# A change to a kernel

A Trainium2 kernel in raw Bass. Each change is traced through the code before it is run; then its result is given, and at the end why.

## The inputs

The reference program's inputs, by name, type and shape:

~~~text
x: float32 [2, 1024, 256]
ctx_1024: float32 [2, 154, 256]
L0_xattn_Wq: float32 [256, 256]
L0_xattn_bq: float32 [256]
L0_xattn_Wk: float32 [256, 256]
L0_xattn_bk: float32 [256]
L0_xattn_Wv: float32 [256, 256]
L0_xattn_bv: float32 [256]
L0_xattn_Wo: float32 [256, 256]
L0_xattn_bo: float32 [256]
L0_ffn_wr: float32 [256, 8]
L0_ffn_br: float32 [8]
L0_ffn_w1: float32 [8, 256, 1024]
L0_ffn_b1: float32 [8, 1024]
L0_ffn_w2: float32 [8, 1024, 256]
L0_ffn_b2: float32 [8, 256]
L1_xattn_wq: float32 [256, 1024]
L1_xattn_wk: float32 [256, 1024]
L1_xattn_wv: float32 [256, 1024]
L1_xattn_wo: float32 [1024, 256]
L1_xattn_bo: float32 [256]
L1_xattn_w1: float32 [256, 1024]
L1_xattn_b1: float32 [1024]
L1_xattn_w2: float32 [1024, 256]
L1_xattn_b2: float32 [256]
L1_xattn_ln1_g: float32 [256]
L1_xattn_ln1_b: float32 [256]
L1_xattn_ln2_g: float32 [256]
L1_xattn_ln2_b: float32 [256]
L1_ffn_norm_weight: float32 [256]
L1_ffn_router_weight: float32 [16, 256]
L1_ffn_router_bias: float32 [16]
L1_ffn_fc1_weight: float32 [12, 1024, 256]
L1_ffn_fc1_bias: float32 [12, 1024]
L1_ffn_fc2_weight: float32 [12, 256, 1024]
L1_ffn_fc2_bias: float32 [12, 256]
L1_ffn_constant_vectors: float32 [2, 256]
~~~

## The kernel

This version passes the check below. Parts that the changes do not touch are left out, as marked.

~~~python
import math
from contextlib import ExitStack
import concourse.bass as bass
from concourse import mybir
F32 = mybir.dt.float32
I32 = mybir.dt.int32
U32 = mybir.dt.uint32
ACT = mybir.ActivationFunctionType
ALU = mybir.AluOpType
X_AXIS = mybir.AxisListType.X
P = 128
D = 256
KC = D // P
BATCH, SEQ, CTX = 2, 1024, 154
N = BATCH * SEQ
TILES = N // P
TPB = SEQ // P
# ... lines 18 to 20 left out
HALF_HEADS = P // HD0
# ... lines 22 to 24 left out
GW = GROUP * CTX
# ... lines 26 to 32 left out
E0, F = 8, 1024
FC = F // P
SLOT_TILES0 = N // P + E0
ROWS0 = SLOT_TILES0 * P
# ... lines 37 to 39 left out
E1, PLAIN = 16, 4
MLPS = E1 - PLAIN
# ... lines 42 to 47 stand in the diff
    ("bq0", (P, KC)), ("bk0", (P, KC)), ("bv0", (P, D)),
    ("bo0", (P, D)), ("vmask", (P, CHUNKS, 2)), ("headmask", (P, HALF_HEADS)),
    ("pairmask", (P, P)), ("g1", (P, KC)), ("be1", (P, KC)), ("g2", (P, KC)),
# ... lines 51 to 57 stand in the diff
             "before0", "tile_no", "base1"}
PLAIN_WIDTH = sum(math.prod(s[1:]) for n, s in SMALL if n not in BROADCAST)
SPREAD_WIDTH = sum(math.prod(s[1:]) for n, s in SMALL if n in BROADCAST)
class Own:
    def __init__(self, eng, sem):
        self.eng, self.sem, self.done, self.ahead = eng, sem, 0, 0
    def then(self, ins):
        ins.then_inc(self.sem, 1)
        self.done += 1
        self.eng.wait_ge(self.sem, self.ahead + self.done)
    def enter(self, i, first, per):
        self.base, self.per = self.done, per
        self.ahead = (i - first) * per
    def leave(self, turns):
        assert self.done - self.base == self.per, (self.done - self.base, self.per)
        self.done = self.base + turns * self.per
        self.ahead = 0
class Core:
    def __init__(self):
        self.count = 0
        self.in_use = []
    def stage_semaphore(self, name):
        self.count += 1
        sem = self.nc.alloc_semaphore(name=f"{name}_{self.count}")
# ... lines 82 to 87 left out
def at_least(eng, sem, value):
    if not isinstance(value, int) or value > 0:
        eng.wait_ge(sem, value)
def wide(ap2, shape, axis):
    return ap2.rearrange("p (e a) -> p e a" if axis == 2 else "p (a e) -> p a e", a=1).to_broadcast(shape)
def statistics(k, own, sums):
    nc = k.nc
    for t in range(TILES):
        last = nc.vector.bn_aggr(k.mv[:, t, :], k.stats[:, t, :])
    own.then(last)
    nc.vector.tensor_scalar(k.rstd[:, :], k.mv[:, :, 1], EPS, None, ALU.add).then_inc(sums, 1)
# ... lines 99 to 101 left out
def normalise_vector(k, dve, own, sums, powers, each=None, taken=False):
    if not taken:
        for t in range(TILES):
            last = k.nc.vector.bn_stats(k.stats[:, t, :], k.X[:, t, :])
        own.then(last)
    statistics(k, own, sums)
    dve.wait_ge(powers, 1)
    for t in range(TILES):
        last = apply_normalisation(k, t)
        if each is not None:
            last.then_inc(each, 1)
    return last
def inverse_roots(k, pool, sums, powers):
    pool.wait_ge(sums, 1)
    k.nc.gpsimd.tensor_tensor(k.rstd[:, :], k.rstd[:, :], k.half_neg[:, 0:TILES],
                              ALU.pow).then_inc(powers, 1)
def context_stage(k):
    nc = k.nc
    with ExitStack() as own_memory:
        def sb(name, shape, dt=F32):
            return own_memory.enter_context(nc.sbuf_tensor(name, shape, dt))
        def sem(name):
            return k.stage_semaphore(name)
# ... lines 125 to 136 left out
        dve_own = sem("dve_own")
        cleared, consts_set = sem("cleared"), sem("consts_set")
# ... lines 139 to 143 left out
        with nc.Block() as block:
            @block.sync
            def _(sp):
# ... lines 147 to 161 left out
                for b in range(BATCH):
                    for h in range(HALVES):
# ... lines 164 to 167 left out
                        if b == h == 0:
                            sp.wait_ge(cleared, 1)
                        sp.dma_start(v0_rows[0:ROWS - full * P, b, h, full, :],
                                     src[full * P:ROWS, :]).then_inc(v0_rows_in, 16)
                sp.dma_start(k.wq0[:, :, :], k.ap["wq0"]).then_inc(k.w0_in, 16)
# ... lines 173 to 184 stand in the diff
                act.dma_start(k.plain_pack[:, :], k.ap["plain_pack"]).then_inc(plain_in, 16)
                act.dma_start(k.spread_pack[:, :],
                              k.ap["spread_pack"].to_broadcast((P, SPREAD_WIDTH))).then_inc(spread_in, 16)
# ... lines 188 to 194 stand in the diff
                nc.gpsimd.tensor_tensor(crs[:, :, :], crs[:, :, :],
                                        k.half_neg[:, 0:4].rearrange("p (b j) -> p b j", b=2),
                                        ALU.pow).then_inc(ctx_roots, 1)
                pool.wait_ge(spread_in, 16)
                for q in range(4):
                    pool.wait_ge(x_kept, q + 1)
                    x = k.X[:, q * TILES // 4:(q + 1) * TILES // 4, :]
                    nc.gpsimd.tensor_tensor(x, x, wide(k.small["bo0"], (P, TILES // 4, D), 1),
                                            ALU.add).then_inc(xb, 1)
                pool.wait_ge(xb, 4)
            @block.tensor
            def _(pe):
# ... lines 207 to 231 left out
            def _(dve):
# ... lines 233 to 301 left out
def attention0_stage(k):
    nc = k.nc
    k.stage_begins()
    with ExitStack() as own_memory:
        def sb(name, shape, dt=F32):
            return own_memory.enter_context(nc.sbuf_tensor(name, shape, dt))
        def sem(name):
            return k.stage_semaphore(name)
# ... lines 310 to 319 left out
        turned = sem("turned")
# ... lines 321 to 329 left out
        dve_own = sem("dve_own")
# ... lines 331 to 334 left out
        with nc.Block() as block:
            @block.tensor
            def _(pe):
# ... lines 338 to 360 left out
                def turn(t, h):
                    pe.wait_ge(raised, 4 * t + 2 * h + 2)
                    for f, (c0, m) in enumerate(FILLS):
# ... lines 364 to 369 left out
                        last.then_inc(turned, 1)
# ... lines 371 to 429 left out
            def _(pool):
                def stage_in(t):
                    at_least(pool, x_turned, t)
                    nc.gpsimd.tensor_copy(xin[:, :], k.XN[:, t, :]).then_inc(x_in_ready, 1)
                k.clear_spent()
                stage_in(0)
                with pool.Fori(1, TILES) as t:
                    stage_in(t)
            @block.scalar
            def _(act):
                def raise_scores(t, h):
                    for g in (2 * h, 2 * h + 1):
                        act.wait_ge(shifted, 4 * t + g + 1)
                        part = k.probs[:, h, (g % 2) * GW:(g % 2 + 1) * GW]
                        nc.scalar.activation(part, part, ACT.Exp, scale=HD0 ** -0.5).then_inc(raised, 1)
                def keep_turned(t, h):
                    at_least(act, summed, 2 * t + h - 1)
                    for f, (c0, m) in enumerate(FILLS):
                        act.wait_ge(turned, 2 * NF * t + NF * h + f + 1)
# ... lines 449 to 471 left out
            def _(dve):
# ... lines 473 to 499 left out
                def divide(t, h):
                    out = k.PS[:, BANK_V, 0:HALF_HEADS * VW].rearrange("p (h v) -> p h v", v=VW)
                    part = inv[:, h * HALF_HEADS:(h + 1) * HALF_HEADS].rearrange("p (h a) -> p h a", a=1)
# ... lines 503 to 505 left out
                    nc.vector.tensor_tensor(O[:, h * HALF_HEADS:(h + 1) * HALF_HEADS, :], out[:, :, 0:HD0],
                                            part.to_broadcast((P, HALF_HEADS, HD0)),
                                            ALU.mult).then_inc(divided, 1)
# ... lines 509 to 539 left out
def experts_stage(k, layer, count, blocks, slots, made, expert_of):
    nc = k.nc
    w1, w2, b1, b2 = (k.ap[f"{layer}{w}"] for w in ("w1", "w2", "b1", "b2"))
    W = blocks * P
# ... lines 544 to 546 left out
    with ExitStack() as own_memory:
        def sb(name, shape, dt=F32):
# ... lines 549 to 555 stand in the diff
        w2_sb = sb("w2_sb", [P, 2, FC, D])
        b1_sb = sb("b1_sb", [P, 2, FC])
        b2_sb = sb("b2_sb", [P, 2, D])
        y = sb("y", [P, 2, blocks, D])
# ... lines 560 to 563 left out
        b2_in = [sem(f"b2_in{r}") for r in range(2)]
        stored = [sem(f"stored{r}") for r in range(2)]
# ... lines 566 to 572 stand in the diff
        def pairs(eng, one):
            one((0, 0), True, False)
            one((0, 1), False, False)
            one((1, 0), False, False)
            with eng.Fori(1, count // 2 - 1) as j:
                one((j, 1), False, False)
                one((j + 1, 0), False, False)
            one((count // 2 - 1, 1), False, True)
        def before(i):
            j, r = i
            return (j, 0) if r else (j - 1, 1)
        def behind(i):
            j, r = i
            return (j + 1, 0) if r else (j, 1)
        def load_second(eng, i):
            j, r = i
            e = expert_of(eng, 2 * j + r)
            eng.dma_start(b2_sb[:, r, :], b2[bass.ds(e, 1), :].to_broadcast((P, D))).then_inc(b2_in[r], 16)
            eng.dma_start(w2_sb[:, r, :, :], w2[bass.ds(e, 1), :, :, :]
                          .rearrange("a p c d -> p (a c) d")).then_inc(w2_in[r], 16)
        with nc.Block() as block:
            @block.sync
            def _(sp):
                def load(i):
# ... lines 597 to 603 stand in the diff
                    at_least(sp, upped, HB * after(i, 2))
                    sp.dma_start(w1_sb[:, r, :, :], w1[bass.ds(e, 1), :, :, :]
                                 .rearrange("a p c f -> p (a c) f")).then_inc(w1_in[r], 16)
                    at_least(sp, bent, HB * after(i, 2))
                    sp.dma_start(b1_sb[:, r, :], b1[bass.ds(e, 1), :, :].rearrange("a p f -> p (a f)"))\
                        .then_inc(b1_in[r], 16)
                load((0, 0))
                load_second(sp, (0, 0))
                load((0, 1))
                load_second(sp, (0, 1))
                with sp.Fori(1, count // 2) as j:
                    load((j, 0))
                    load((j, 1))
            @block.tensor
            def _(pe):
                def turn(i):
# ... lines 620 to 626 left out
                    last.then_inc(turned, 1)
                def up(i, first):
                    j, r = i
                    pe.wait_ge(w1_in[r], 16 * (j + 1))
                    pe.wait_ge(xT_ready, after(i))
# ... lines 632 to 641 left out
                def down(i):
                    j, r = i
                    pe.wait_ge(w2_in[r], 16 * (j + 1))
                    pe.wait_ge(bent, HB * after(i))
# ... lines 646 to 651 left out
                    last.then_inc(downed, 1)
                def tile(i, first, last):
# ... lines 654 to 656 left out
                    if not first:
                        down(before(i))
                turn((0, 0))
                pairs(pe, tile)
                down((count // 2 - 1, 1))
            @block.scalar
            def _(act):
                def bend(i):
                    j, r = i
                    act.wait_ge(b1_in[r], 16 * (j + 1))
                    at_least(act, downed, after(i, 2))
                    for q in range(HB):
                        act.wait_ge(upped, HB * after(i, 1) + q + 1)
                        for f in range(q * CPB, (q + 1) * CPB):
                            last = nc.scalar.activation(
# ... lines 672 to 692 stand in the diff
                    j, r = i
                    dve.wait_ge(turned, after(i))
                    at_least(dve, upped, HB * after(i, 2))
# ... lines 696 to 706 stand in the diff
                def tile(i, first, last):
                    if not last:
                        keep_x(behind(i))
                    if not first:
                        keep_y(before(i))
                keep_x((0, 0))
                pairs(dve, tile)
                keep_y((count // 2 - 1, 1))
def router_tensor(k, pe, experts, weights, xn_ready, turned, hT, hT_ready, scored):
    nc = k.nc
    for t in range(TILES + 2):
        if t < TILES:
# ... lines 719 to 723 left out
            last.then_inc(turned, 1)
# ... lines 725 to 730 left out
def router_scalar(k, act, turned, hT, hT_ready, scored):
    for t in range(TILES):
        act.wait_ge(turned, t + 1)
# ... lines 734 to 739 left out
    for step, to in ((1, odd), (2, even), (4, odd), (8, even)):
# ... lines 741 to 744 left out
def first_of_largest(k, own, one_hot, scores, top, order, experts):
    nc = k.nc
    shape = (P, TILES, experts)
# ... lines 748 to 752 left out
def route0_stage(k):
    nc = k.nc
    with ExitStack() as own_memory:
        def sb(name, shape, dt=F32):
            return own_memory.enter_context(nc.sbuf_tensor(name, shape, dt))
        def sem(name):
            return k.stage_semaphore(name)
# ... lines 760 to 772 left out
        dve_own, sums, powers = sem("dve_own"), sem("sums"), sem("powers")
        xn_ready, turned, hT_ready, scored = sem("xn_ready"), sem("turned"), sem("hT_ready"), sem("scored")
        chosen, ranked, slots_ready, scattered = sem("chosen"), sem("ranked"), sem("slots_ready"), sem("scattered")
# ... lines 776 to 787 left out
        with nc.Block() as block:
            @block.tensor
            def _(pe):
# ... lines 791 to 794 left out
                def project(n, weights, bank, taken, made):
# ... lines 796 to 803 left out
                    last.then_inc(made, 1)
# ... lines 805 to 839 left out
            def _(act):
                def square_keys(n):
                    rows = CTX_SPLIT[n % 2][1]
                    act.wait_ge(k_made, n + 1)
                    at_least(act, k_sums, n)
                    nc.scalar.activation(sq[0:rows, :], k.PS[0:rows, BANK_K:BANK_K + 2, :],
                                         ACT.Square).then_inc(sq_made, 1)
                def keep_values(n):
                    b, j = divmod(n, 2)
                    rows = CTX_SPLIT[j][1]
                    act.wait_ge(v_made, n + 1)
                    nc.scalar.activation(vn[0:rows, b, j, :], k.PS[0:rows, BANK_V:BANK_V + 2, :],
                                         ACT.Copy).then_inc(v_taken, 1)
                square_keys(0)
                keep_values(0)
                router_scalar(k, act, turned, hT, hT_ready, scored)
                for n in range(1, 4):
                    square_keys(n)
                    keep_values(n)
                for n in range(BATCH * IC):
                    b, i = divmod(n, IC)
                    act.wait_ge(m_made, n + 1)
                    nc.scalar.activation(k.keyval1[:, b, i, :], k.PS[:, M_BANKS[n % 2], 0:D],
                                         ACT.Copy).then_inc(m_taken, 1)
            @block.gpsimd
            def _(pool):
                def root_keys(n):
                    b, j = divmod(n, 2)
                    rows = CTX_SPLIT[j][1]
                    pool.wait_ge(k_sums, n + 1)
                    nc.gpsimd.tensor_tensor(ss[0:rows, b, j, :], ss[0:rows, b, j, :],
                                            k.half_pos[0:rows, 0:H1], ALU.pow).then_inc(k_roots, 1)
# ... lines 872 to 883 stand in the diff
                        root_keys(3)
                pool.wait_ge(scattered, 16 * TILES)
            @block.vector
            def _(dve):
                own = Own(dve, dve_own)
# ... lines 889 to 897 left out
                def unit_keys(n):
# ... lines 899 to 904 left out
                    view = kn[0:rows, b, j, :].rearrange("p (h d) -> p h d", h=H1)
# ... lines 906 to 911 stand in the diff
                    apply_normalisation(k, t).then_inc(xn_ready, 1)
# ... lines 913 to 915 left out
                own.then(nc.vector.tensor_tensor(
                    logits[:, :, :], k.PS[:, BANK_R, 0:TILES * E0].rearrange("p (t e) -> p t e", t=TILES),
                    wide(k.small["br0"], (P, TILES, E0), 1), ALU.add))
                first_of_largest(k, own, one_hot[:, :, :], logits[:, :, :], top[:, :], k.small["order0"], E0)
# ... lines 920 to 939 left out
                nc.vector.tensor_copy(k.slot0[:, :], slot[:, :]).then_inc(slots_ready, 1)
# ... lines 941 to 950 left out
                for n in range(BATCH * IC):
# ... lines 952 to 955 left out
                    nc.vector.tensor_tensor(kvT[:, n % 2, :], k.PS[:, PAIR_BANKS[n % 2], 0:P], k.small["pairmask"],
                                            ALU.mult).then_inc(kvT_ready, 1)
def attention1_stage(k):
    nc = k.nc
    k.stage_begins()
    with ExitStack() as own_memory:
        def sb(name, shape, dt=F32):
            return own_memory.enter_context(nc.sbuf_tensor(name, shape, dt))
        def sem(name):
            return k.stage_semaphore(name)
# ... lines 966 to 979 left out
        rs1 = sb("rs1", [P, 1])
# ... lines 981 to 988 stand in the diff
            "q_made", "squared", "q_summed", "q_rooted", "qn_ready"))
# ... lines 990 to 993 left out
        upped, bent, downed, x_ready, xn_free = (sem(n) for n in (
            "upped", "bent", "downed", "x_ready", "xn_free"))
        BANK_Q, BANK_QT, BANK_H, BANK_Y, BANK_T = 0, 2, 4, 6, 7
        with nc.Block() as block:
# ... lines 998 to 1005 stand in the diff
                one(1, "bcda")
# ... lines 1007 to 1015 left out
            @block.tensor
            def _(pe):
# ... lines 1018 to 1066 left out
                def g(t, last_x1):
# ... lines 1068 to 1072 left out
                    last.then_inc(downed, 1)
# ... lines 1074 to 1089 left out
                pe.wait_ge(w_in, 48)
# ... lines 1091 to 1093 left out
            def _(act):
# ... lines 1095 to 1105 left out
                def bend(t):
                    at_least(act, downed, t)
                    for q in range(2):
                        act.wait_ge(upped, 2 * t + q + 1)
                        for f in range(4 * q, 4 * q + 4):
                            last = nc.scalar.activation(
                                hT[:, f, :], k.PS[:, BANK_H + q, (f - 4 * q) * P:(f - 4 * q + 1) * P],
                                ACT.Gelu, bias=k.small["mb1"][:, f:f + 1])
# ... lines 1114 to 1119 left out
                    if "f" in steps:
                        bend(s - 2)
# ... lines 1122 to 1134 stand in the diff
                    .then_inc(powers2, 1)
                def root_q(t):
                    pool.wait_ge(q_summed, t + 1)
                    at_least(pool, qn_ready, t)
# ... lines 1139 to 1150 left out
                turns(pool, turn)
            @block.vector
# ... lines 1153 to 1162 stand in the diff
                for t in range(TILES):
                    last = nc.vector.bn_aggr(mean2[:, t, :], k.stats[:, t, :])
# ... lines 1165 to 1168 left out
                def normalise_again(t):
                    at_least(dve, xh_turned, t)
                    nc.vector.tensor_scalar(xh[:, :], k.XN[:, t, :], mean2[:, t, 0:1], rstd2[:, bass.ds(t, 1)],
                                            ALU.subtract, ALU.mult).then_inc(xh_ready, 1)
                def keep_xh(t):
                    dve.wait_ge(xh_turned, t + 1)
                    at_least(dve, q_made, t)
# ... lines 1176 to 1185 left out
                def unit_q(t):
# ... lines 1187 to 1190 left out
                    nc.vector.tensor_tensor(
                        qn[:, :].rearrange("p (h d) -> p h d", h=H1),
                        k.PS[:, BANK_Q:BANK_Q + 2, :].rearrange("p b (h d) -> p (b h) d", d=HD1),
                        wide(rn[:, :], (P, H1, HD1), 2), ALU.mult).then_inc(qn_ready, 1)
# ... lines 1195 to 1205 left out
                def normalise_x1(t):
                    dve.wait_ge(x1_rooted, t + 1)
                    at_least(dve, xh1_turned, t)
                    nc.vector.tensor_scalar(xh1[:, :], x1[:, 0, :], mv1[:, 0:1], rs1[:, 0:1],
                                            ALU.subtract, ALU.mult).then_inc(xh1_ready, 1)
# ... lines 1211 to 1218 left out
                def finish(t):
                    dve.wait_ge(downed, t + 1)
# ... lines 1221 to 1241 left out
                def counted(s, steps, batch=0):
                    if isinstance(s, int):
                        turn(s, steps, batch)
                    else:
                        first, turns_ = (3, TPB - 3) if batch == 0 else (TPB + 1, TPB - 2)
# ... lines 1247 to 1252 left out
def route1_stage(k):
    nc = k.nc
    with ExitStack() as own_memory:
        def sb(name, shape, dt=F32):
            return own_memory.enter_context(nc.sbuf_tensor(name, shape, dt))
        def sem(name):
            return k.stage_semaphore(name)
        hT = sb("hT2", [P, 3, KC, P])
        wide3 = [P, TILES, E1]
        logits, probs, first, second, both = (sb(n, wide3) for n in ("logits1", "probs1", "first", "second", "both"))
        rank, work = (sb(n, wide3) for n in ("rank1", "work1"))
        earlier = sb("earlier1", [P, TILES + 1, E1])
        top, total, kept, gate_sum = (sb(n, [P, TILES]) for n in ("top1", "total1", "kept1", "gate_sum"))
        gate = sb("gate", [P, 2, TILES])
        where = sb("where", [P, 2, TILES])
        drop = sb("drop", [P, 2, TILES])
        junk = sb("junk", [P, D])
        square = sb("square_sum", [P, TILES])
        dve_own, sums, powers, sums2, powers2 = (sem(n) for n in ("dve_own", "sums", "powers", "sums2", "powers2"))
# ... lines 1272 to 1278 stand in the diff
                router_tensor(k, pe, E1, k.small["wr1"], xn_ready, turned, hT, hT_ready, scored)
                pe.wait_ge(chosen, 1)
                nc.tensor.matmul(k.PS[:, 3, 0:TILES * E1], k.small["tri"][:, :], both[:, :, :],
                                 start=True, stop=False)
                nc.tensor.matmul(k.PS[:, 3, 0:TILES * E1], k.small["ones"][:, :], earlier[:, 0:TILES, :],
                                 start=False, stop=True).then_inc(ranked, 1)
            @block.scalar
            def _(act):
                own = Own(act, act_own)
                for t in range(TILES):
                    act.wait_ge(ln_ready, t + 1)
                    own.then(nc.scalar.activation(junk[:, :], k.XN[:, t, :], ACT.Square,
                                                  accum_out=square[:, t:t + 1]))
                act.sem_inc(squared, 1)
                router_scalar(k, act, turned, hT, hT_ready, scored)
                act.wait_ge(raising, 1)
                nc.scalar.activation(probs[:, :, :], probs[:, :, :], ACT.Exp).then_inc(raised, 1)
            @block.gpsimd
            def _(pool):
                inverse_roots(k, pool, sums, powers)
# ... lines 1299 to 1310 stand in the diff
            def _(dve):
                own = Own(dve, dve_own)
                normalise_vector(k, dve, own, sums, powers, ln_ready, True)
                dve.wait_ge(ln_ready, TILES)
                dve.wait_ge(squared, 1)
                nc.vector.tensor_scalar(square[:, :], square[:, :], 1.0 / D, EPS, ALU.mult, ALU.add)\
                    .then_inc(sums2, 1)
                dve.wait_ge(powers2, 1)
                for t in range(TILES):
                    nc.vector.scalar_tensor_tensor(k.XN[:, t, :], k.XN[:, t, :], square[:, t:t + 1],
                                                   k.small["nw"][:, :], ALU.mult, ALU.mult).then_inc(xn_ready, 1)
# ... lines 1322 to 1349 left out
                for n, one_hot in enumerate((first, second)):
# ... lines 1351 to 1359 left out
                    nc.vector.tensor_copy(k.slot1[:, n, :], where[:, n, :]).then_inc(rows_known, 1)
                own.then(nc.vector.tensor_scalar(drop[:, :, :], drop[:, :, :], -1.0, 1.0, ALU.mult, ALU.add))
                own.then(nc.vector.tensor_tensor(gate[:, :, :], gate[:, :, :], drop[:, :, :], ALU.mult))
                own.then(nc.vector.tensor_tensor(gate_sum[:, :], gate[:, 0, :], gate[:, 1, :], ALU.add))
# ... lines 1364 to 1366 left out
                own.then(nc.vector.tensor_tensor(
                    gate[:, :, :], gate[:, :, :],
                    gate_sum[:, :].rearrange("p (a t) -> p a t", a=1).to_broadcast((P, 2, TILES)), ALU.mult))
                own.then(nc.vector.tensor_tensor(first[:, :, :], first[:, :, :], wide(gate[:, 0, :], wide3, 2),
                                                 ALU.mult))
                own.then(nc.vector.tensor_tensor(second[:, :, :], second[:, :, :], wide(gate[:, 1, :], wide3, 2),
# ... lines 1373 to 1382 stand in the diff
                    for c in range(2):
                        own.then(nc.vector.scalar_tensor_tensor(
                            k.X[:, t, :], k.small["cv"][:, c, :], k.plain[:, t, 2 + c:3 + c], k.X[:, t, :],
                            ALU.mult, ALU.add))
def combine_stage(k):
    nc = k.nc
    with ExitStack() as own_memory:
        def sem(name):
# ... lines 1391 to 1412 stand in the diff
                                                   k.X[:, t, :], ALU.mult, ALU.add).then_inc(x_ready, 1)
            @block.sync
            def _(sp):
                for t in range(0, TILES, 2):
                    sp.wait_ge(x_ready, t + 2)
                    sp.dma_start(k.out[t * P:(t + 2) * P, :].rearrange("(t p) d -> p t d", p=P),
                                 k.X[:, t:t + 2, :]).then_inc(stored, 16)
                sp.wait_ge(stored, 16 * TILES // 2)
def build(nc, ap, out, until=9):
    with ExitStack() as ctx:
        def sb(name, shape, dt=F32):
            return ctx.enter_context(nc.sbuf_tensor(name, shape, dt))
        def sem(name):
# ... lines 1426 to 1438 stand in the diff
        k.half_neg = sb("half_neg", [P, H1 * 4])
# ... lines 1440 to 1443 left out
        k.small, at = {}, {True: 0, False: 0}
        for name, shape in SMALL:
            spread, width = name in BROADCAST, math.prod(shape[1:])
            part = (k.spread_pack if spread else k.plain_pack)[:, at[spread]:at[spread] + width]
            at[spread] += width
            k.small[name] = part if len(shape) == 2 else part.rearrange("p (a b) -> p a b", a=shape[1])
        k.ident = k.small["ident"]
        k.PS = ctx.enter_context(nc.psum_tensor("PS", [P, 8, 512], F32))
        k.slot0 = sb("slot0", [P, TILES], U32)
        k.expert0 = sb("expert0", [P, SLOT_TILES0], I32)
        with ExitStack() as keyval:
            def sb_kv(name, shape):
                return keyval.enter_context(nc.sbuf_tensor(name, shape, F32))
# ... lines 1457 to 1464 stand in the diff
                    return first.enter_context(nc.sbuf_tensor(name, shape, F32))
# ... lines 1466 to 1475 left out
        if until >= 2:
            experts_stage(k, "e0", SLOT_TILES0, 1, k.slots0, k.made0,
                          lambda eng, tile: eng.value_load(k.expert0[0:1, bass.ds(tile, 1)],
                                                           min_val=0, max_val=E0 - 1))
# ... lines 1480 to 1486 stand in the diff
            experts_stage(k, "e1", MLPS, CAP // P, k.slots1, k.made1, lambda eng, tile: tile)
            combine_stage(k)
        if until < 9:
            done = sem("done_")
            with nc.Block() as block:
                @block.sync
                def _(sp):
                    sp.dma_start(out.rearrange("(t p) d -> p t d", p=P), k.X[:, :, :]).then_inc(done, 16)
                    sp.wait_ge(done, 16)
def kernel(**inputs):
    import numpy as np
# ... lines 1498 to 1509 left out
def lay_out(inputs):
# ... lines 1511 to 1514 left out
    def f32(a):
        return np.ascontiguousarray(a, dtype=np.float32)
# ... lines 1517 to 1522 left out
    part = np.arange(P)
    e8, e16 = np.arange(E0), np.arange(E1)
    laid = {
# ... lines 1526 to 1542 left out
        "wr0": rows(g["L0_ffn_wr"]), "br0": g["L0_ffn_br"].reshape(1, E0),
        "wr1": rows(g["L1_ffn_router_weight"].T), "br1": g["L1_ffn_router_bias"].reshape(1, E1),
        "nw": g["L1_ffn_norm_weight"].reshape(1, D), "cv": g["L1_ffn_constant_vectors"].reshape(1, 2 * D),
        "e0w1": g["L0_ffn_w1"].reshape(E0, KC, P, F).transpose(0, 2, 1, 3),
        "e0w2": g["L0_ffn_w2"].reshape(E0, FC, P, D).transpose(0, 2, 1, 3),
        "e0b1": g["L0_ffn_b1"].reshape(E0, FC, P).transpose(0, 2, 1), "e0b2": g["L0_ffn_b2"],
        "e1w1": g["L1_ffn_fc1_weight"].transpose(0, 2, 1).reshape(MLPS, KC, P, F).transpose(0, 2, 1, 3),
        "e1w2": g["L1_ffn_fc2_weight"].transpose(0, 2, 1).reshape(MLPS, FC, P, D).transpose(0, 2, 1, 3),
# ... lines 1551 to 1556 stand in the diff
        "tile_no": f32(np.arange(SLOT_TILES0))[None],
        "base1": f32(np.where(e16 < PLAIN, SKIP, (e16 - PLAIN) * CAP))[None],
    }
    small = {name: laid.pop(name) for name, _ in SMALL}
    laid["plain_pack"] = np.concatenate([a.reshape(P, -1) for n, a in small.items() if n not in BROADCAST], 1)
    laid["spread_pack"] = np.concatenate([a.reshape(1, -1) for n, a in small.items() if n in BROADCAST], 1)
    return {name: np.ascontiguousarray(a) for name, a in laid.items()}
~~~

## The check

Each version is built for the chip and then run in the instruction-level simulator with its race detector on. The run must end, and the outputs must be finite and agree with the reference within bounds. A version can fail by a data race, a semaphore race, a deadlock, NaN or inf, wrong values, a read of memory that it has not written, or a refusal by the build. The simulator fills memory that was never written with NaN and refuses most reads of bytes that still belong to an earlier tile. The race detector takes semaphore waits and drains, with what follows from them, as order. Queue order serves between TensorE's matmuls and transposes, except in the row-tile case below; on another engine it does not order a compute instruction's write after an earlier compute instruction's read, whatever the distance. It also counts as data races, when nothing orders them, two engines on one PSUM bank and 32-partition quadrant, reads included; two matmuls from different row tiles of one tiling mode into one bank and quadrant; and two Pool instructions in which different Q7 cores both read or both write the same 16 partitions, the cores being counted from each operand's start partition. A wait on an engine's compute instruction covers its earlier compute instructions. Most reads of SBUF or PSUM bytes last written under another tensor's name are refused, padding included.

## Change 1, to the kernel above

~~~diff
--- before.py
+++ after.py
@@ -42,6 +42,7 @@
 CAP = N * 2 // E1
 ROWS1 = MLPS * CAP
 ZM = 4
+SLOT_STORES = -(-ROWS0 // (ZM * P)) + -(-ROWS1 // (ZM * P))
 SKIP = 1 << 20
 ROUTER_BANKS = (0, 1, 7)
 SMALL = (
@@ -51,7 +52,7 @@
     ("be2", (P, KC)), ("bo1", (P, D)), ("mb1", (P, FC)), ("mb2", (P, D)),
     ("wr0", (P, KC, E0)), ("br0", (P, E0)), ("wr1", (P, KC, E1)), ("br1", (P, E1)),
     ("nw", (P, D)), ("cv", (P, 2, D)), ("tri", (P, P)), ("ones", (P, P)), ("ident", (P, P)),
-    ("order0", (P, E0)), ("order1", (P, E1)), ("thresh0", (P, TILES)),
+    ("token_no", (P, TILES)), ("order0", (P, E0)), ("order1", (P, E1)), ("thresh0", (P, TILES)),
     ("before0", (P, E0, E0)), ("tile_no", (P, SLOT_TILES0)), ("base1", (P, E1)),
 )
 BROADCAST = {"bo0", "bo1", "mb2", "br0", "br1", "nw", "cv", "bv0", "order0", "order1", "thresh0",
@@ -173,12 +174,12 @@
                 sp.dma_start(k.wo0[:, :, :], k.ap["wo0"]).then_inc(k.w0_in, 16)
                 for to, name in ((k.wk1, "wk1"), (k.wv1, "wv1"), (k.wo1, "wo1")):
                     sp.dma_start(to[:, :, :], k.ap[name]).then_inc(k.kv_w_in, 16)
-                sp.wait_ge(cleared, 2)
+                sp.wait_ge(cleared, 3)
                 for rows, buffer in ((ROWS0, k.slots0), (ROWS1, k.slots1)):
                     for a in range(0, rows, ZM * P):
                         m = min(ZM, (rows - a) // P)
-                        sp.dma_start(buffer[a:a + m * P, :].rearrange("(p m) d -> p (m d)", m=m),
-                                     k.zeros[:, 0:m * D]).then_inc(k.zeroed, 16)
+                        sp.dma_start(buffer[a:a + m * P, :].rearrange("(p m) d -> p m d", m=m),
+                                     k.zeros[:, 0:m, :]).then_inc(k.zeroed, 16)
                 sp.wait_ge(k.w0_in, 32)
             @block.scalar
             def _(act):
@@ -188,7 +189,8 @@
             @block.gpsimd
             def _(pool):
                 nc.gpsimd.memset(v0_rows[:, :, :, CHUNKS - 1, :], 0.0).then_inc(cleared, 1)
-                nc.gpsimd.memset(k.zeros[:, :], 0.0).then_inc(cleared, 1)
+                nc.gpsimd.memset(k.zeros[:, :, 0:D], 0.0).then_inc(cleared, 1)
+                nc.gpsimd.memset(k.zeros[:, :, D:D + 1], float(SKIP)).then_inc(cleared, 1)
                 pool.wait_ge(consts_set, 2)
                 inverse_roots(k, pool, x_sums, x_roots)
                 pool.wait_ge(ctx_sums, 1)
@@ -549,7 +551,9 @@
             return own_memory.enter_context(nc.sbuf_tensor(f"{layer}_{name}", shape, dt))
         def sem(name):
             return k.stage_semaphore(f"{layer}_{name}")
-        rows = sb("rows", [P, 2, blocks, D])
+        rows = sb("rows", [P, 2, blocks, D + 1])
+        numbers = sb("numbers", [P, count, blocks])
+        to = sb("to", [P, 2, blocks], U32)
         xT = sb("rowsT", [P, 2, KC, W])
         hT = sb("hT", [P, 2, FC, W])
         w1_sb = sb("w1_sb", [P, 2, KC, F])
@@ -566,7 +570,7 @@
         turned, xT_ready = sem("rows_turned"), sem("rowsT_ready")
         upped = sem("upped")
         bent = sem("bent")
-        downed, y_ready = sem("downed"), sem("y_ready")
+        downed, y_ready, numbered = sem("downed"), sem("y_ready"), sem("numbered")
         def after(i, back=0):
             j, r = i
             return 2 * j + r + 1 - back
@@ -597,7 +601,7 @@
                     j, r = i
                     tile = 2 * j + r
                     e = expert_of(sp, tile)
-                    at_least(sp, turned, after(i, 2))
+                    at_least(sp, numbered, after(i, 2))
                     sp.dma_start(rows[:, r, :, :],
                                  slots.rearrange("(i n p) d -> i p n d", p=P, n=blocks)[bass.ds(tile, 1), :, :, :]
                                  .rearrange("a p n d -> p (a n) d")).then_inc(rows_in[r], 16)
@@ -672,21 +676,25 @@
                                 hT[:, r, f, :], k.PS[:, q, (f - q * CPB) * W:(f - q * CPB + 1) * W],
                                 ACT.Gelu, bias=b1_sb[:, r, f:f + 1])
                         last.then_inc(bent, 1)
-                def store(i):
-                    j, r = i
-                    act.wait_ge(y_ready, after(i))
-                    act.dma_start(made.rearrange("(i n p) d -> i p n d", p=P, n=blocks)[bass.ds(2 * j + r, 1), :, :, :]
-                                  .rearrange("a p n d -> p (a n) d"), y[:, r, :, :]).then_inc(stored[r], 16)
                 def tile(i, first, last):
                     bend(i)
-                    if not first:
-                        store(before(i))
-                        if not last:
-                            load_second(act, behind(i))
+                    if not first and not last:
+                        act.wait_ge(y_ready, after(before(i)))
+                        load_second(act, behind(i))
                 pairs(act, tile)
-                store((count // 2 - 1, 1))
+            @block.gpsimd
+            def _(pool):
+                def store(i):
+                    pool.wait_ge(y_ready, after(i))
+                    pool.wait_ge(k.zeroed, 16)
+                    for n in range(blocks):
+                        nc.gpsimd.indirect_dma_start(
+                            out=made, out_offset=bass.IndirectOffsetOnAxis(ap=to[:, i[1], n:n + 1], axis=0),
+                            in_=y[:, i[1], n, :], in_offset=None, bounds_check=made.shape[0] - 1,
+                            oob_is_err=False).then_inc(stored[i[1]], 16)
+                pairs(pool, lambda i, first, last: store(i))
                 for r in range(2):
-                    act.wait_ge(stored[r], 16 * (count // 2))
+                    pool.wait_ge(stored[r], 16 * blocks * (count // 2))
             @block.vector
             def _(dve):
                 def keep_x(i):
@@ -696,11 +704,15 @@
                     nc.vector.tensor_copy(xT[:, r, :, :],
                                           k.PS[:, BANK_X, 0:KC * W].rearrange("p (c w) -> p c w", c=KC))\
                         .then_inc(xT_ready, 1)
+                    nc.vector.tensor_copy(numbers[:, bass.ds(2 * j + r, 1), :],
+                                          rows[:, r:r + 1, :, D]).then_inc(numbered, 1)
                 def keep_y(i):
                     j, r = i
                     dve.wait_ge(b2_in[r], 16 * (j + 1))
                     dve.wait_ge(downed, after(i))
-                    at_least(dve, stored[r], 16 * j)
+                    at_least(dve, stored[r], 16 * blocks * j)
+                    dve.wait_ge(numbered, after(i))
+                    nc.vector.tensor_copy(to[:, r:r + 1, :], numbers[:, bass.ds(2 * j + r, 1), :])
                     nc.vector.tensor_tensor(
                         y[:, r, :, :], k.PS[:, BANK_Y + r, 0:blocks * D].rearrange("p (n d) -> p n d", n=blocks),
                         b2_sb[:, r:r + 1, :].to_broadcast((P, blocks, D)), ALU.add).then_inc(y_ready, 1)
@@ -872,12 +884,12 @@
                 inverse_roots(k, pool, sums, powers)
                 root_keys(0)
                 root_keys(1)
-                pool.wait_ge(k.zeroed, 16 * (-(-ROWS0 // (ZM * P)) + -(-ROWS1 // (ZM * P))))
+                pool.wait_ge(k.zeroed, 16 * SLOT_STORES)
                 pool.wait_ge(slots_ready, 1)
                 for t in range(TILES):
                     nc.gpsimd.indirect_dma_start(
                         out=k.slots0, out_offset=bass.IndirectOffsetOnAxis(ap=k.slot0[:, t:t + 1], axis=0),
-                        in_=k.XN[:, t, :], in_offset=None).then_inc(scattered, 16)
+                        in_=k.rows_out[:, t, :], in_offset=None).then_inc(scattered, 16)
                     if t == 3:
                         root_keys(2)
                     if t == 6:
@@ -906,6 +918,7 @@
                     dve.wait_ge(k_copied, n + 1)
                     nc.vector.tensor_tensor(view, view, wide(norms, (rows, H1, HD1), 2),
                                             ALU.mult).then_inc(kn_ready, 1)
+                nc.vector.tensor_copy(k.rows_out[:, :, D], k.small["token_no"])
                 statistics(k, own, sums)
                 dve.wait_ge(powers, 1)
                 for t in range(TILES):
@@ -981,8 +994,9 @@
         xh1 = sb("xh1", [P, D])
         xh1T = sb("xh1T", [P, KC, P])
         hT = sb("hT1", [P, FC, P])
-        w_in, gathered = sem("w_in"), sem("gathered")
-        dve_own, pool_own, act_own = sem("dve_own"), sem("pool_own"), sem("act_own")
+        w_in = sem("w_in")
+        made_in = [sem(f"made_in{q}") for q in range(4)]
+        dve_own, x_whole = sem("dve_own"), sem("x_whole")
         sums, powers, sums2, powers2 = sem("sums"), sem("powers"), sem("sums2"), sem("powers2")
         xh_ready, xh_turned, xhT_ready = sem("xh_ready"), sem("xh_turned"), sem("xhT_ready")
         q_made, squared, q_summed, q_rooted, qn_ready = (sem(n) for n in (
@@ -998,8 +1012,15 @@
             @block.sync
             def _(sp):
                 sp.dma_start(wq[:, :, :], k.ap["wq1"]).then_inc(w_in, 16)
+                for q in range(4):
+                    sp.dma_start(k.XN[:, q * TILES // 4:(q + 1) * TILES // 4, :],
+                                 k.made0[q * N // 4:(q + 1) * N // 4, :]
+                                 .rearrange("(t p) d -> p t d", p=P)).then_inc(made_in[q], 16)
                 sp.dma_start(w1[:, :, :], k.ap["mw1"]).then_inc(w_in, 16)
                 sp.dma_start(w2[:, :, :], k.ap["mw2"]).then_inc(w_in, 16)
+                for a in range(0, 2 * N, ZM * P):
+                    sp.dma_start(k.made1[a:a + ZM * P, :].rearrange("(p m) d -> p m d", m=ZM),
+                                 k.zeros[:, :, 0:D]).then_inc(k.zeroed, 16)
                 sp.wait_ge(w_in, 48)
             def turns(eng, one):
                 one(0, "ba")
@@ -1122,13 +1143,7 @@
                 turns(act, turn)
             @block.gpsimd
             def _(pool):
-                own = Own(pool, pool_own)
                 k.clear_spent()
-                for t in range(TILES):
-                    nc.gpsimd.indirect_dma_start(
-                        out=k.XN[:, t, :], out_offset=None, in_=k.made0,
-                        in_offset=bass.IndirectOffsetOnAxis(ap=k.slot0[:, t:t + 1], axis=0))\
-                        .then_inc(gathered, 16)
                 inverse_roots(k, pool, sums, powers)
                 pool.wait_ge(sums2, 1)
                 nc.gpsimd.tensor_tensor(rstd2[:, :], rstd2[:, :], k.half_neg[:, 0:TILES], ALU.pow)\
@@ -1153,10 +1168,14 @@
             def _(dve):
                 own = Own(dve, dve_own)
                 for t in range(TILES):
-                    dve.wait_ge(gathered, 16 * TILES)
-                    last = nc.vector.tensor_tensor(k.X[:, t, :], k.X[:, t, :], k.XN[:, t, :], ALU.add)
+                    dve.wait_ge(made_in[t * 4 // TILES], 16)
+                    nc.vector.tensor_tensor(k.X[:, t, :], k.X[:, t, :], k.XN[:, t, :], ALU.add)\
+                        .then_inc(x_whole, 1)
+                for t in range(TILES):
+                    dve.wait_ge(x_whole, t + 1)
+                    last = nc.vector.bn_stats(k.stats[:, t, :], k.X[:, t, :])
                 own.then(last)
-                own.then(normalise_vector(k, dve, own, sums, powers))
+                own.then(normalise_vector(k, dve, own, sums, powers, taken=True))
                 for t in range(TILES):
                     last = nc.vector.bn_stats(k.stats[:, t, :], k.XN[:, t, :])
                 own.then(last)
@@ -1272,7 +1291,7 @@
         xn_ready, turned, hT_ready, scored = sem("xn_ready"), sem("turned"), sem("hT_ready"), sem("scored")
         ln_ready, squared, raising, raised = sem("ln_ready"), sem("squared"), sem("raising"), sem("raised")
         chosen, ranked, rows_known, scattered = sem("chosen"), sem("ranked"), sem("rows_known"), sem("scattered")
-        act_own = sem("act_own")
+        act_own, numbers_set = sem("act_own"), sem("numbers_set")
         with nc.Block() as block:
             @block.tensor
             def _(pe):
@@ -1299,12 +1318,18 @@
                 pool.wait_ge(sums2, 1)
                 nc.gpsimd.tensor_tensor(square[:, :], square[:, :], k.half_neg[:, 0:TILES], ALU.pow)\
                     .then_inc(powers2, 1)
+                pool.wait_ge(k.zeroed, 16 * (SLOT_STORES + 2 * N // (ZM * P)))
                 for n in range(2):
                     pool.wait_ge(rows_known, n + 1)
+                    if n:
+                        pool.wait_ge(scattered, 16 * TILES)
+                        nc.gpsimd.tensor_scalar(k.rows_out[:, :, D], k.rows_out[:, :, D], float(N), None, ALU.add)\
+                            .then_inc(numbers_set, 1)
+                        pool.wait_ge(numbers_set, 1)
                     for t in range(TILES):
                         nc.gpsimd.indirect_dma_start(
                             out=k.slots1, out_offset=bass.IndirectOffsetOnAxis(ap=k.slot1[:, n, t:t + 1], axis=0),
-                            in_=k.XN[:, t, :], in_offset=None, bounds_check=ROWS1 - 1,
+                            in_=k.rows_out[:, t, :], in_offset=None, bounds_check=ROWS1 - 1,
                             oob_is_err=False).then_inc(scattered, 16)
                 pool.wait_ge(scattered, 16 * 2 * TILES)
             @block.vector
@@ -1373,10 +1398,7 @@
                                                  ALU.mult))
                 own.then(nc.vector.tensor_tensor(k.plain[:, :, :], first[:, :, 0:PLAIN], second[:, :, 0:PLAIN],
                                                  ALU.add))
-                own.then(nc.vector.tensor_scalar(drop[:, :, :], where[:, :, :], float(SKIP), None, ALU.is_lt))
-                own.then(nc.vector.tensor_tensor(k.gate1[:, :, :], gate[:, :, :], drop[:, :, :], ALU.mult))
-                own.then(nc.vector.tensor_tensor(where[:, :, :], where[:, :, :], drop[:, :, :], ALU.mult))
-                own.then(nc.vector.tensor_copy(k.read1[:, :, :], where[:, :, :]))
+                nc.vector.tensor_copy(k.gate1[:, :, :], gate[:, :, :])
                 for t in range(TILES):
                     own.then(nc.vector.scalar_tensor_tensor(k.X[:, t, :], k.XN[:, t, :], k.plain[:, t, 1:2],
                                                             k.X[:, t, :], ALU.mult, ALU.add))
@@ -1391,22 +1413,21 @@
             return k.stage_semaphore(name)
         Y = own_memory.enter_context(nc.sbuf_tensor("Y", [P, 2, TILES, D], F32))
         PART = TILES // 4
-        gathered = [sem(f"gathered{q}") for q in range(4)]
+        made_in = [sem(f"made_in{q}") for q in range(4)]
         own_sem, x_ready, stored = sem("dve_own"), sem("x_ready"), sem("stored")
         with nc.Block() as block:
-            @block.gpsimd
-            def _(pool):
-                for t in range(TILES):
+            @block.scalar
+            def _(act):
+                for q in range(4):
                     for n in range(2):
-                        nc.gpsimd.indirect_dma_start(
-                            out=Y[:, n, t, :], out_offset=None, in_=k.made1,
-                            in_offset=bass.IndirectOffsetOnAxis(ap=k.read1[:, n, t:t + 1], axis=0))\
-                            .then_inc(gathered[t // PART], 16)
+                        act.dma_start(Y[:, n, q * PART:(q + 1) * PART, :],
+                                      k.made1[n * N + q * PART * P:n * N + (q + 1) * PART * P, :]
+                                      .rearrange("(t p) d -> p t d", p=P)).then_inc(made_in[q], 16)
             @block.vector
             def _(dve):
                 own = Own(dve, own_sem)
                 for t in range(TILES):
-                    dve.wait_ge(gathered[t // PART], 16 * 2 * PART)
+                    dve.wait_ge(made_in[t // PART], 16 * 2)
                     own.then(nc.vector.scalar_tensor_tensor(k.X[:, t, :], Y[:, 0, t, :], k.gate1[:, 0, t:t + 1],
                                                             k.X[:, t, :], ALU.mult, ALU.add))
                     nc.vector.scalar_tensor_tensor(k.X[:, t, :], Y[:, 1, t, :], k.gate1[:, 1, t:t + 1],
@@ -1426,13 +1447,16 @@
             return ctx.enter_context(nc.semaphore(name))
         k = Core()
         k.nc, k.ap, k.out = nc, ap, out
-        k.slots0 = nc.dram_tensor("slots0", [ROWS0, D], F32, kind="Internal").ap()
-        k.made0 = nc.dram_tensor("made0", [ROWS0, D], F32, kind="Internal").ap()
-        k.slots1 = nc.dram_tensor("slots1", [ROWS1, D], F32, kind="Internal").ap()
+        k.slots0 = nc.dram_tensor("slots0", [ROWS0, D + 1], F32, kind="Internal").ap()
+        k.made0 = nc.dram_tensor("made0", [N, D], F32, kind="Internal").ap()
+        k.slots1 = nc.dram_tensor("slots1", [ROWS1, D + 1], F32, kind="Internal").ap()
         k.heads0 = nc.dram_tensor("heads0", [BATCH, H0, CTX, HD0], F32, kind="Internal").ap()
-        k.made1 = nc.dram_tensor("made1", [ROWS1, D], F32, kind="Internal").ap()
+        k.made1 = nc.dram_tensor("made1", [2 * N, D], F32, kind="Internal").ap()
         k.X = sb("X", [P, TILES, D])
-        k.XN = sb("XN", [P, TILES, D])
+        k.rows_out = sb("rows_out", [P, TILES, D + 1])
+        k.XN = k.rows_out[:, :, 0:D]
+        k.zeros = sb("zeros", [P, ZM, D + 1])
+        k.zeroed = sem("zeroed")
         k.stats = sb("stats", [P, TILES, 6])
         k.mv = sb("mv", [P, TILES, 2])
         k.rstd = sb("rstd", [P, TILES])
@@ -1457,8 +1481,6 @@
             k.cnT = sb_kv("cnT", [P, KC, BATCH, CTX])
             k.wk1, k.wv1 = sb_kv("wk1", [P, KC, INNER]), sb_kv("wv1", [P, KC, INNER])
             k.wo1 = sb_kv("wo1", [P, IC, D])
-            k.zeros = sb_kv("zeros", [P, ZM * D])
-            k.zeroed = keyval.enter_context(nc.semaphore("zeroed"))
             k.kv_w_in = keyval.enter_context(nc.semaphore("kv_w_in"))
             with ExitStack() as first:
                 def sb1(name, shape):
@@ -1480,7 +1502,6 @@
             attention1_stage(k)
         if until >= 4:
             k.slot1 = sb("slot1", [P, 2, TILES], U32)
-            k.read1 = sb("read1", [P, 2, TILES], U32)
             k.gate1 = sb("gate1", [P, 2, TILES])
             k.plain = sb("plain", [P, TILES, PLAIN])
             route1_stage(k)
@@ -1551,6 +1572,7 @@
         "e1b1": g["L1_ffn_fc1_bias"].reshape(MLPS, FC, P).transpose(0, 2, 1), "e1b2": g["L1_ffn_fc2_bias"],
         "tri": f32(part[:, None] < part[None, :]), "ones": np.ones((P, P), np.float32),
         "ident": np.eye(P, dtype=np.float32),
+        "token_no": f32(part[:, None] + P * np.arange(TILES)),
         "order0": f32(E0 - e8)[None], "order1": f32(E1 - e16)[None],
         "thresh0": f32(P * np.arange(TILES))[None],
         "before0": f32(e8[None, :] < e8[:, None]).reshape(1, -1),
~~~

### Trace

1. The hunks in order.
 - Constants: `SLOT_STORES`; small input `token_no` (P, 16).
 - Context stage: `k.zeros` gets a column D holding SKIP, `cleared` is awaited at 3, and the slot-zeroing DMAs become 3-D.
 - Experts: `rows` is D+1 wide; `numbers`, `to`, `numbered` are new. SP waits `numbered`. The store moves from ACT to an indirect Pool scatter, with counts times `blocks`.
 - route0: the zeroed constant is named, the scatter source is `k.rows_out`, and DVE fills column D.
 - attention1: made0 is loaded by four SP DMAs and made1 is zeroed. `gathered` and the Pool/ACT own semaphores go, and `x_whole` comes.
 - route1: a new `zeroed` wait, `numbers_set`, Pool adds N, and gate1 is a plain copy.
 - combine: ACT loads replace the gathers.
 - build: made0 [N, D], made1 [2N, D], slots D+1 wide; `k.XN` is a view of `rows_out`; zeros and zeroed move outward; `read1` is gone. lay_out adds `token_no`.

2. Context: can SP send unset zeros? Pool memsets v0_rows, then `k.zeros[:, :, 0:D]`, then `[:, :, D:D+1]`, each adding 1. `sp.wait_ge(cleared, 3)` requires all three. The earlier `wait_ge(cleared, 1)` is met first by the v0_rows memset, the only one it needs. ROWS0 = 24*128 = 3072 and ROWS1 = 12*256 = 3072, with m = 4, so there are 6+6 = 12 stores and `SLOT_STORES` = 12. Both sides have shape (128, 4, 257). Closed.

3. `rows_out` column D: DVE copies `token_no` into it in route0 before `statistics`. The scatter follows `slots_ready`, a later DVE increment, which covers the copy. `token_no` is not in BROADCAST, so it is a (P, 16) part of plain_pack. The memory and the packed data are both sized from SMALL. Every later XN write ends at column D-1, including the attention1 DMA, so column D survives to route1.

4. Experts, the load: may SP overwrite `rows` while PE or DVE still reads it? For tile 2 (j=1, r=0) SP waits `numbered >= 1`, which is tile 0. In keep_x DVE waits `turned >= 1` and then copies the numbers, so both readers have finished. For tile 23 the value is 22, tile 21. The numbers copy reads `rows[:, r:r+1, :, D]`. PE can have turned that tile only after its load, and DVE waits on `turned`, so the landing is ordered by what follows from that wait. The `rows_in` wait itself is in the left-out turn lines, but `turn` used the same rows before.
 Could the new wait close a cycle? keep_x(i-2) needs turned(i-2) and upped(i-4), neither of which needs load(i). Closed.

5. Experts, the numbers: keep_y(i) waits `numbered >= after(i)`. At i=(0,0) keep_x for tiles 0, 1 and 2 has been issued, and the value 1 covers tile 0's write. In a middle trip, tile (5,1), keep_x(6,0) writes numbers[12] and keep_y(5,0) reads numbers[10]. Last, keep_y(11,1) reads entry 23 with wait 24, and `count` = 24 keeps it in range. Both copy shapes are (P, 1, blocks).

6. Can `to` or `y` be rewritten under a scatter? keep_y waits `stored[r] >= 16*blocks*j`. At e1, j=3, that is 96 = three earlier tiles times two DMAs. Tile j's own DMAs need a y_ready not yet given, so no early partial count fills in for them. `to` is written before the add that carries `y_ready`, and a wait on that add covers the copy. Pool's `pairs` visits every tile once: 2+1+2*(count/2-2)+1 = count. The final wait is 16*blocks*(count/2), 192 at both layers. Closed with exact equality.

7. ACT loses the store but keeps the `y_ready` wait for before(i) ahead of `load_second(behind(i))`. Tiles i-1 and i+1 share r. y_ready(i-1) means down(i-1) has read w2 and DVE has read b2. On the last tile no load exists. DVE writes y only once stored permits it, and that depends on Pool alone, which waits on y_ready and a `zeroed` already past 16. No cycle.

8. Values in made0: token_no = p + 128t, and the load rearranges "(t p) d -> p t d", the same map. Each of the 2048 tokens is in one slot, so all rows are written. Padding rows carry 1048576, beyond the bound 2047, and are skipped. Float to U32 is exact at these values. Several scatters in flight target different rows.

9. attention1: quarter q holds tiles 4q..4q+3, and `t * 4 // TILES` gives the same q. Each quarter has its own semaphore and one DMA, so 16 is complete. DVE's bn_stats waits `x_whole >= t+1`, and 16 covers every add before XN is overwritten by the normalisation. `taken=True` avoids a second bn_stats. Is a removed semaphore still named in ACT's left-out lines? Those lines are not printed; printed Pool and ACT lines do not use them.

10. made1 zeroing: 4096/512 = 8 DMAs, sum 20*16 = 320. attention1 does not wait for them, but `k.zeros` and `k.zeroed` now live in the outer stack. route1 Pool waits 16*(12+8) = 320 before scattering, and e1 comes later. No smaller `zeroed` wait is live while these increments land: route0's 192 and e0's 16 precede them.

11. route1 numbers: at n=1 Pool waits `scattered >= 256`, all sixteen first DMAs, before adding 2048 to column D, then waits `numbers_set`. The DMAs read the new column. DVE meanwhile reads only columns 0..D-1. The add is a legal fp32 SBUF operation whose cores stay on their own partitions. Is `rows_known` ordered after the XN writes? It comes from DVE after them.

12. Dropped or plain choices: their slot index fails the bound ROWS1-1, nothing reaches made1, and its row stays zero. The unmasked gate multiplies zero. gate1's copy follows an own wait on gate, and later own waits cover it. Real choices write rows token or N+token, matching combine's `n * N + q * PART * P`. There each quarter waits 32 for two DMAs. e1's Pool drained all stores first.

13. Space: zeros adds 4112 bytes per partition outside keyval. Experts at e1 total roughly 65 KiB beside about 32 KiB of X and rows_out, plus small inputs, far under 208 KiB. The context stage, where zeros existed before, grows by little over a hundred bytes. The Trainium skill's SBUF page requires element-aligned starts; the 1028-byte rows are multiples of 4.

14. Weighing: no fault is established. The riskiest new access is the scatter reading `to` and `y` against DVE's next write, closed by `at_least(dve, stored[r], 16 * blocks * j)`. Next is the in-place column add, closed by `pool.wait_ge(scattered, 16 * TILES)`. Residual doubt lies in left-out lines using `k.XN` as a view or the removed semaphores. The forecast is a pass.

Verdict before the run: it passes the check (chance of passing: 83 in 100).

### Result

The version passed the check.

## Why change 1 passed

A near version deadlocked:

~~~text
DeadlockException: Deadlock detected!
simulate(): machine quiescent with 6 timeline(s) still parked — deadlock:
  Core 0: PL waits for DVE, DVE waits for PL.
  The program has branches, so an instruction said to be still to come may never run.
  Core 0: PL is stuck at I-2528 (EventSemaphore, just before kernel.py:690): e0_y_ready_82 (Sem160) is 0 and must be >= 1. DVE I-2592 (TensorTensor, kernel.py:713) would add 1, but comes 2 instructions after I-2588, where DVE is stuck; 5 more instructions would add to it.
[cut]
~~~

From that version to this one:

~~~diff
--- before.py
+++ after.py
@@ -553,4 +553,5 @@
             return k.stage_semaphore(f"{layer}_{name}")
         rows = sb("rows", [P, 2, blocks, D + 1])
+        numbers = sb("numbers", [P, count, blocks])
         to = sb("to", [P, 2, blocks], U32)
         xT = sb("rowsT", [P, 2, KC, W])
@@ -570,5 +571,5 @@
         upped = sem("upped")
         bent = sem("bent")
-        downed, y_ready, to_ready = sem("downed"), sem("y_ready"), sem("to_ready")
+        downed, y_ready, numbered = sem("downed"), sem("y_ready"), sem("numbered")
         def after(i, back=0):
             j, r = i
@@ -601,5 +602,5 @@
                     tile = 2 * j + r
                     e = expert_of(sp, tile)
-                    at_least(sp, to_ready, after(i, 2))
+                    at_least(sp, numbered, after(i, 2))
                     sp.dma_start(rows[:, r, :, :],
                                  slots.rearrange("(i n p) d -> i p n d", p=P, n=blocks)[bass.ds(tile, 1), :, :, :]
@@ -704,11 +705,13 @@
                                           k.PS[:, BANK_X, 0:KC * W].rearrange("p (c w) -> p c w", c=KC))\
                         .then_inc(xT_ready, 1)
-                    at_least(dve, stored[r], 16 * blocks * j)
-                    nc.vector.tensor_copy(to[:, r, :], rows[:, r, :, D]).then_inc(to_ready, 1)
+                    nc.vector.tensor_copy(numbers[:, bass.ds(2 * j + r, 1), :],
+                                          rows[:, r:r + 1, :, D]).then_inc(numbered, 1)
                 def keep_y(i):
                     j, r = i
                     dve.wait_ge(b2_in[r], 16 * (j + 1))
                     dve.wait_ge(downed, after(i))
-                    dve.wait_ge(to_ready, after(i))
+                    at_least(dve, stored[r], 16 * blocks * j)
+                    dve.wait_ge(numbered, after(i))
+                    nc.vector.tensor_copy(to[:, r:r + 1, :], numbers[:, bass.ds(2 * j + r, 1), :])
                     nc.vector.tensor_tensor(
                         y[:, r, :, :], k.PS[:, BANK_Y + r, 0:blocks * D].rearrange("p (n d) -> p n d", n=blocks),
~~~

The easiest place to break is the reuse of `to` and `y`. DVE runs `keep_x(behind(i))` before `keep_y(before(i))`. At tile (0,1) that is keep_x(1,0), then keep_y(0,0).

The near version had `at_least(dve, stored[r], 16 * blocks * j)` inside keep_x. At (1,0) in layer e0 it asks for stored[0] >= 16. Only Pool's store (0,0) adds that, after y_ready >= 1, and y_ready first rises in keep_y(0,0), which is still behind the blocked wait on DVE. The message agrees: PL is stuck because `e0_y_ready_82` is 0 and must be >= 1, and TensorTensor I-2592 comes after I-2588, where DVE is stuck. I-2588 is likely that stored wait; the message does not print it.

Here the line added to keep_x only copies column D into `numbers[:, bass.ds(2 * j + r, 1), :]`. Each tile has its own entry, so no store has to finish first, and SP can reload `rows` on `numbered`. The stored wait moved to keep_y. At keep_y(1,0), keep_y(0,0) has already been issued, so Pool can supply the 16. The wait still stands ahead of the writes to `to` and `y`, so reuse stays ordered.

The deciding rule comes from the code and the message: a wait must not stand ahead, on its own engine, of the instruction its producer needs.

On a chip. No chip run of this version is shown, and a pass in the simulator leaves that open.

The trace in hindsight. The forecast was right. Step 6 decided it, with its stored count before the write of `to`, and step 7 added that DVE's stored wait depends on Pool. Step 5 placed keep_x(6,0) beside keep_y(5,0), but no step set the stored wait against that order, so the "No cycle" of step 7 is true yet thinly argued. The recounted 12 stores, 320, 256, 96 and 192 all hold. Step 4 leaned on the left-out `turn` lines for the landing of `rows`, and step 12 on left-out lines for the dropped slot index. The pass settles for the simulator the doubt of steps 9 and 14 about left-out uses of removed semaphores and of `k.XN` as a view.

To carry over. When a software-pipelined loop gains a wait for buffer reuse, check whether the engine issues, before that wait, the instruction that lets the awaited store start. Run the first reuse trip in that engine's issue order, here keep_x(1,0) before keep_y(0,0).
